# A change to a kernel

A Trainium2 kernel in raw Bass. Each change is traced through the code before it is run; then its result is given, and at the end why.

## The inputs

From the reference program:

~~~python
kernel_name = 'mk_cond_resid_d4_seqx_r4_e9dcd7'
~~~

The reference program's inputs, by name, type and shape:

~~~text
x: float32 [128, 64, 256]
itok_B_0_7: int32 [128]
condB_deltat: float32 [128]
itok_B_0_63: int32 [128]
L0_cond_weight: float32 [8, 256, 256]
L0_cond_bias: float32 [8, 256]
L1_cond_amplitudes: float32 [64]
L1_cond_frequencies: float32 [64]
L2_cond_W: float32 [64, 256, 256]
L2_cond_b: float32 [64, 256]
L3_cond_wi: float32 [1024, 256]
L3_cond_wo: float32 [256, 1024]
L3_cond_common_wi_a: float32 [16, 256]
L3_cond_common_wi_b: float32 [1024, 16]
L3_cond_common_wo_a: float32 [16, 1024]
L3_cond_common_wo_b: float32 [256, 16]
L3_cond_experts_wi_a: float32 [8, 16, 256]
L3_cond_experts_wi_b: float32 [8, 1024, 16]
L3_cond_experts_wo_a: float32 [8, 16, 1024]
L3_cond_experts_wo_b: float32 [8, 256, 16]
~~~

## The kernel

This version passes the check below. Parts that the changes do not touch are left out, as marked.

~~~python
from contextlib import ExitStack
import numpy as np
import concourse.bass as bass
from concourse import mybir
FP32 = mybir.dt.float32
F32R = mybir.dt.float32r
BF16 = mybir.dt.bfloat16
I32 = mybir.dt.int32
ALU = mybir.AluOpType
ACT = mybir.ActivationFunctionType
P = 128
BATCH, SEQ, D = 128, 64, 256
F = 1024
EXPERTS, RANK = 8, 16
CATEGORIES = 64
SPG = 4
GT = SPG * SEQ
GROUPS = BATCH // SPG
TILES = GT // P
HALVES = D // P
# ... lines 21 to 25 left out
STACK_LOWS, STACK_MIDS, STACK_ROWS = 16, 48, 96
ALPHA = 2.0
REST_PLACES = 3
# ... lines 29 to 35 left out
    return np.arange(P, dtype=np.float32).reshape(P, 1)
def cond_resid_kernel(nc, x, experts, delta_t, cats, w0, b0, amplitudes, frequencies, w2, b2, wi, wo,
# ... lines 38 to 45 left out
    with ctx:
        def sb(name, shape, dtype=FP32, stack=ctx):
            return stack.enter_context(nc.sbuf_tensor(name, shape, dtype))
        def sem(name):
            return ctx.enter_context(nc.semaphore(name))
        ident = sb("ident", [P, P])
        numbers_sb = sb("numbers_sb", [P, 1])
        wi_hi, wi_lo = (sb(f"wi_{n}", [P, HALVES, F], F32R) for n in ("hi", "lo"))
        wo_hi, wo_lo = (sb(f"wo_{n}", [P, FT, D], F32R) for n in ("hi", "lo"))
        factors = sb("factors", [P, EXPERTS, FT + HALVES, 2 * RANK], F32R)
        w0_parts = sb("w0_parts", [P, EXPERTS, PARTS, HALVES * D], BF16)
        lora_stack = sb("lora_stack", [P, EXPERTS, F + D], BF16)
        spread_sb = sb("spread_sb", [4 * RANK, STACK_ROWS], F32R)
        bias = sb("bias", [P, 2 * HALVES, BATCH])
# ... lines 60 to 90 stand in the diff
        spread_in = sb("spread_in", [4 * RANK, STACK_ROWS], FP32, scratch)
        lora_parts = sb("lora_parts", [P, PARTS, F + D], BF16, scratch)
        scratch.close()
# ... lines 94 to 100 stand in the diff
        y0_sin = sb("y0_sin", [P, HALVES, GT])
        y1 = sb("y1", [P, HALVES, GT])
# ... lines 103 to 109 stand in the diff
        stack = sb("stack", [P, GT], BF16)
        y3 = sb("y3", [P, HALVES, GT])
        ib_stage = sb("ib_stage", [P, SPG, F], BF16)
        ob_stage = sb("ob_stage", [P, SPG, D], BF16)
        hid_pair = sb("hid_pair", [P, FT, 2, GT], F32R)
        out_sb = sb("out_sb", [P, TILES, D])
        banks = [ctx.enter_context(nc.psum_tensor(f"bank{n}", [P, 512], FP32)) for n in range(8)]
        def halves(bank):
            return bank[:, :].rearrange("p (h t) -> p h t", h=HALVES)
        turn_bank = banks[0]
        front_bank = banks[1]
# ... lines 121 to 127 left out
        in_rot = sem("in_rot")
        in_ia = sem("in_ia")
        in_oa = sem("in_oa")
        in_lora_b = sem("in_lora_b")
        in_common = sem("in_common")
        in_wi = [sem("in_wi0"), sem("in_wi1")]
        in_wo = sem("in_wo")
# ... lines 135 to 137 left out
        in_w0 = [sem(f"in_w0_{i}") for i in range(EXPERTS)]
# ... lines 139 to 144 left out
        parts_saved = sem("parts_saved")
        in_stack = sem("in_stack")
        hot_cast = sem("hot_cast")
        hot_done = sem("hot_done")
        common_scaled = sem("common_scaled")
        pre_full = sem("pre_full")
        pre_high = sem("pre_high")
# ... lines 152 to 158 stand in the diff
        out_stored = sem("out_stored")
        x_turned = sem("x_turned")
        l0_full = sem("l0_full")
        l2_full = sem("l2_full")
# ... lines 163 to 187 left out
        low2_summed, low2_high, low2_split = (sem(f"low2_{n}") for n in ("summed", "high", "split"))
# ... lines 189 to 202 left out
        ob_staged = sem("ob_staged")
        factors_staged = sem("factors_staged")
        SPLIT2, SPLIT3, COPY = "two float32r parts", "three bfloat16 parts", "a copy"
        JOBS = []
# ... lines 207 to 221 stand in the diff
            how, name, n = JOBS[j]
            bank = banks[JOB_BANK[j]]
            if name == "w0":
                return bank[:, :], [w0_parts[:, n, q, :] for q in range(PARTS)]
            if name == "ia":
                return (bank[:, 0:256].rearrange("p (h e r) -> p h e r", h=HALVES, e=EXPERTS),
                        [factors[:, :, FT:FT + HALVES, RANK * q:RANK * (q + 1)].rearrange("p e h r -> p h e r")
                         for q in range(2)])
            if name == "oa":
                return (bank[:, :].rearrange("p (k e r) -> p k e r", k=4, e=EXPERTS),
                        [factors[:, :, 4 * n:4 * n + 4, RANK * q:RANK * (q + 1)].rearrange("p e k r -> p k e r")
                         for q in range(2)])
            if name == "ib":
                return bank[:, :], [lora_parts[:, q, 512 * n:512 * (n + 1)] for q in range(PARTS)]
            if name == "ob":
                return bank[:, 0:D], [lora_parts[:, q, F:F + D] for q in range(PARTS)]
            if name == "cib":
                return bank[0:RANK, :], (cib_t[:, 512 * n:512 * (n + 1)],)
            if name == "cob":
                return bank[0:RANK, 0:D], (cob_t[:, :],)
            if name == "bias":
                return bank[:, :].rearrange("p (h b) -> p h b", h=2 * HALVES), (bias[:],)
            if name == "wi":
                k, c = n % 2, slice(512 * (n // 2), 512 * (n // 2) + 512)
                return bank[:, :], (wi_hi[:, k, c], wi_lo[:, k, c])
            if name == "wo":
                t = slice(2 * n, 2 * n + 2)
                return bank[:, :].rearrange("p (k d) -> p k d", k=2), (wo_hi[:, t, :], wo_lo[:, t, :])
        SP, SCALAR, VECTOR = mybir.EngineType.SP, mybir.EngineType.Activation, mybir.EngineType.DVE
        def job_rest(j):
            columns = D if JOBS[j][1] == "ob" else 512
            return rest[:, THREES.index(j) % REST_PLACES, 0:columns]
        def group_indices(engine, which, q):
            _, values = nc.values_load_multi_w_load_instructions(
                index[0:1, which, bass.ds(SPG * q, SPG)], engines=(engine,), min_val=0,
                max_val=(EXPERTS, CATEGORIES)[which] - 1,
# ... lines 258 to 261 left out
        def _(sp):
            def load_w0(e):
                sp.dma_start(w0_nat[:, e], w0[e].rearrange("(h p) d -> p h d", p=P)).then_inc(in_w0[e], 16)
            def load_lora_b(nat, factors, t):
                sp.dma_start(nat[:, t, :].rearrange("p (e r) -> p e r", e=EXPERTS),
# ... lines 267 to 285 stand in the diff
            sp.dma_start(b0_nat[:], b0).then_inc(in_bias, 16)
# ... lines 287 to 294 stand in the diff
                load_lora_b(ib_nat, experts_wi_b, t)
# ... lines 296 to 301 stand in the diff
                             ).then_inc(w2_in[s], 16)
            def load_rotation(q):
                sp.dma_start(rotation[:], rotation_dram[:, bass.ds(GT * q, GT)].partition_broadcast(P)
# ... lines 305 to 309 left out
            categories = group_indices(SP, 1, 0)
            for s in range(SPG):
                load_w2(0, s, categories[s])
# ... lines 313 to 319 stand in the diff
            sp.dma_start(rotation_dram[1].rearrange("(b s) -> b s", s=SEQ), rot[:, 13, :]).then_inc(rot_saved, 16)
            sp.wait_ge(rot_saved, 32)
            load_rotation(0)
            sp.wait_ge(parts_saved, 16)
            for (w_part, _), row in STACK_ROW.items():
                sp.dma_start(lora_stack[row:row + RANK],
                             parts_dram[w_part].rearrange("(e r) c -> r e c", r=RANK)).then_inc(in_stack, 16)
# ... lines 327 to 352 left out
        def _(pool):
# ... lines 354 to 358 left out
            TWO_PI = 2.0 * np.pi
            ROUND = 1.5 * 2.0 ** 23
            C1 = 6.28125
# ... lines 362 to 370 stand in the diff
            for at, offset, shift in ((4, 0.0, 0.0), (5, 0.25, 0.5 * np.pi)):
                angle = 8 if at == 4 else 9
                then(nc.gpsimd.tensor_scalar(rot[:, at, :], rot[:, 3, :], float(1.0 / TWO_PI), offset, ALU.mult, ALU.add))
                then(nc.gpsimd.tensor_scalar(rot[:, 6, :], rot[:, at, :], ROUND, None, ALU.add))
                then(nc.gpsimd.tensor_scalar(rot[:, 7, :], rot[:, 6, :], -ROUND, None, ALU.add))
                before = rot[:, 3, :]
                for piece, to in ((C1, at), (C2, at), (C3, at)):
                    then(nc.gpsimd.tensor_scalar(rot[:, 6, :], rot[:, 7, :], -piece, None, ALU.mult))
                    then(nc.gpsimd.tensor_tensor(rot[:, to, :], rot[:, 6, :], before, ALU.add))
                    before = rot[:, to, :]
                then(nc.gpsimd.tensor_scalar(rot[:, 6, :], rot[:, at, :], shift, LIMIT, ALU.add, ALU.min))
                last = nc.gpsimd.tensor_scalar(rot[:, angle, :], rot[:, 6, :], -LIMIT, None, ALU.max)
                if at == 4:
                    then(last)
# ... lines 385 to 394 stand in the diff
            nc.gpsimd.tensor_tensor(rot[:, 13, :], rot[:, 2, :], rot[:, 10, :], ALU.mult).then_inc(rot_trig, 1)
            def w2_take_high(q):
                for s in range(SPG):
                    pool.wait_ge(w2_high[s], q + 1)
                    nc.gpsimd.tensor_tensor(w2_raw[:, s, :], w2_raw[:, s, :], w2_parts[:, s, 0, :],
                                            ALU.subtract).then_inc(w2_rested[s], 1)
            def w2_take_mid(q):
                for s in range(SPG):
                    pool.wait_ge(w2_mid[s], q + 1)
                    nc.gpsimd.tensor_tensor(w2_parts[:, s, 2, :], w2_raw[:, s, :], w2_parts[:, s, 1, :],
                                            ALU.subtract).then_inc(w2_split[s], 1)
# ... lines 406 to 414 left out
            w2_take_high(1)
            w2_take_mid(1)
            add_bias2(1)
            with pool.Fori(0, GROUPS - 2) as g:
                w2_take_high(g + 2)
                w2_take_mid(g + 2)
                add_bias2(g + 2)
        @block.scalar
        def _(act):
            act.dma_start(cib_nat[:], common_wi_b.rearrange("(t p) r -> p t r", p=P)).then_inc(in_common, 16)
# ... lines 425 to 438 stand in the diff
            def x_take_mid(q):
                act.wait_ge(x_rested, q + 1)
                nc.scalar.copy(x_parts[:, 1], x_rest[:]).then_inc(x_mid, 1)
            def y1_take_high(q):
                act.wait_ge(y1_done, q + 1)
                nc.scalar.copy(y1_parts[:, 0], y1[:]).then_inc(y1_high, 1)
            def y1_take_mid(q):
                act.wait_ge(y1_rested, q + 1)
                nc.scalar.copy(y1_parts[:, 1], y1_rest[:]).then_inc(y1_mid, 1)
# ... lines 448 to 451 left out
            def low_take_high(q, summed, high):
                act.wait_ge(summed, q + 1)
                nc.scalar.copy(low_pair[0:2 * RANK], low[:]).then_inc(high, 1)
            def stack_take_high(q, full, high):
                act.wait_ge(full, q + 1)
                nc.scalar.copy(stack[0:STACK_ROWS], stack_bank).then_inc(high, 1)
            def stack_take_mid(q, rested, mid):
                act.wait_ge(rested, q + 1)
                nc.scalar.copy(stack[0:STACK_MIDS], stack_rest[0:STACK_MIDS]).then_inc(mid, 1)
# ... lines 461 to 464 left out
            def w2_take_high(q, samples=range(SPG)):
                for s in samples:
                    act.wait_ge(w2_in[s], 16 * q + 16)
                    nc.scalar.copy(w2_parts[:, s, 0, :], w2_raw[:, s, :]).then_inc(w2_high[s], 1)
            def w2_take_mid(q, samples=range(SPG)):
                for s in samples:
                    act.wait_ge(w2_rested[s], q + 1)
                    nc.scalar.copy(w2_parts[:, s, 1, :], w2_raw[:, s, :]).then_inc(w2_mid[s], 1)
# ... lines 473 to 477 left out
            def stage_ib(experts_of, samples):
                for s in samples:
                    last = nc.scalar.copy(ib_stage[0:STACK_ROWS, s, :],
                                          lora_stack[0:STACK_ROWS, bass.ds(experts_of[s], 1), 0:F].rearrange("p o c -> p (o c)"))
                last.then_inc(ib_staged, len(samples))
            def body(g, middle, front):
# ... lines 484 to 492 left out
                if middle:
                    experts_of = group_indices(SCALAR, 0, n)
# ... lines 495 to 503 left out
                if front:
                    w2_take_mid(n + 1)
                if middle:
                    stage_ib(experts_of, [2, 3])
# ... lines 508 to 511 left out
                    stack_take_high(n, spread1_full, stack1_high)
                take_out(g)
                if middle:
# ... lines 515 to 537 stand in the diff
            act.wait_ge(in_stack, 16 * len(STACK_ROW))
            low_take_high(0, low1_summed, low1_high)
            w2_take_mid(1, [0, 1])
# ... lines 541 to 543 left out
            w2_take_mid(1, [2, 3])
# ... lines 545 to 550 left out
        def _(dve):
            dve.wait_ge(in_index, 32)
            nc.vector.tensor_scalar(index[:, 0, :], index_given[:, 0, :], 0, EXPERTS - 1, ALU.max, ALU.min)
            nc.vector.tensor_scalar(index[:, 1, :], index_given[:, 1, :], 0, CATEGORIES - 1, ALU.max, ALU.min
                                    ).then_inc(index_ready, 1)
            def index_rows():
                dve.wait_ge(in_bias, 64)
                dve.wait_ge(in_numbers, 16)
                nc.vector.tensor_copy(index_f[:], index_all[:]).then_inc(hot_cast, 1)
# ... lines 560 to 586 stand in the diff
                                                 w0_parts[:, bass.ds(experts_of[s], 1)].rearrange("p o k c -> p (o k c)"))
                last.then_inc(w0_staged, len(samples))
            def stage_ob(experts_of):
                for s in range(SPG):
                    last = nc.vector.tensor_copy(ob_stage[0:STACK_ROWS, s, :],
                                                 lora_stack[0:STACK_ROWS, bass.ds(experts_of[s], 1), F:F + D].rearrange("p o c -> p (o c)"))
                last.then_inc(ob_staged, 1)
            def stage_ib(experts_of):
                for s in range(SPG):
                    last = nc.vector.tensor_copy(ib_stage[0:STACK_ROWS, s, :],
                                                 lora_stack[0:STACK_ROWS, bass.ds(experts_of[s], 1), 0:F].rearrange("p o c -> p (o c)"))
                last.then_inc(ib_staged, SPG)
            def stage_factors(experts_of):
                for s in range(SPG):
                    last = nc.vector.tensor_copy(factors_stage[:, s].rearrange("p k r -> p (k r)"),
                                                 factors[:, bass.ds(experts_of[s], 1)].rearrange("p o k r -> p (o k r)"))
                last.then_inc(factors_staged, 1)
            def x_take_rest(q):
                dve.wait_ge(x_high, q + 1)
                nc.vector.tensor_tensor(x_rest[:], halves(turn_bank), x_parts[:, 0], ALU.subtract).then_inc(x_rested, 1)
# ... lines 607 to 611 left out
            def x_take_low(q):
                dve.wait_ge(x_mid, q + 1)
                nc.vector.tensor_tensor(x_parts[:, 2], x_rest[:], x_parts[:, 1], ALU.subtract).then_inc(x_split, 1)
# ... lines 615 to 623 left out
            def rotate(q):
                dve.wait_ge(rotation_in, 16 * q + 16)
                dve.wait_ge(y0_done, q + 1)
                nc.vector.tensor_tensor(y0_cos[:], y0[:], rotation[:, 0, :].unsqueeze(1).to_broadcast([P, HALVES, GT]),
                                        ALU.mult).then_inc(y0_cos_done, 1)
                nc.vector.tensor_tensor(y0_sin[:], y0[:], rotation[:, 1, :].unsqueeze(1).to_broadcast([P, HALVES, GT]),
                                        ALU.mult).then_inc(y0_sin_done, 1)
# ... lines 631 to 635 left out
            def y1_take_rest(q):
                dve.wait_ge(y1_high, q + 1)
                nc.vector.tensor_tensor(y1_rest[:], y1[:], y1_parts[:, 0], ALU.subtract).then_inc(y1_rested, 1)
            def y1_take_low(q):
                dve.wait_ge(y1_mid, q + 1)
                nc.vector.tensor_tensor(y1_parts[:, 2], y1_rest[:], y1_parts[:, 1], ALU.subtract).then_inc(y1_split, 1)
# ... lines 642 to 646 left out
            def low_take_low(q, high, split):
                dve.wait_ge(high, q + 1)
                nc.vector.tensor_tensor(low_pair[2 * RANK:4 * RANK], low[:], low_pair[0:2 * RANK], ALU.subtract
                                        ).then_inc(split, 1)
            def stack_take_rest(q, high, rested):
                dve.wait_ge(high, q + 1)
                nc.vector.tensor_tensor(stack_rest[0:STACK_MIDS], stack_bank[0:STACK_MIDS],
                                        stack[0:STACK_MIDS], ALU.subtract).then_inc(rested, 1)
            def stack_take_low(q, mid, done):
                dve.wait_ge(mid, q + 1)
                nc.vector.tensor_tensor(stack[0:STACK_LOWS], stack_rest[0:STACK_LOWS],
                                        stack[0:STACK_LOWS], ALU.subtract).then_inc(done, 1)
# ... lines 659 to 663 left out
            def y2_take_low(q):
                dve.wait_ge(y2_high, q + 1)
                nc.vector.tensor_tensor(y2_pair[:, :, 1], y2[:, bass.ds(q % 2, 1)].rearrange("p o h t -> p (o h) t"),
                                        y2_pair[:, :, 0], ALU.subtract).then_inc(y2_split, 1)
# ... lines 668 to 672 left out
            def body(g, middle, front):
# ... lines 674 to 685 left out
                if middle:
                    experts_of = group_indices(VECTOR, 0, n)
                    l2_sum(n)
                if front:
                    stage_w0(next_experts_of, [2, 3])
# ... lines 691 to 699 stand in the diff
                    l0_sum(m)
                    rotate(m)
                    rotate_sum(m)
# ... lines 703 to 705 left out
                if middle:
                    low_take_low(n, low1_high, low1_split)
                if front:
                    y1_take_rest(m)
                if middle:
                    stack_take_rest(n, stack1_high, stack1_rested)
                    stage_ob(experts_of)
                    stack_take_low(n, stack1_mid, stack1_done)
# ... lines 714 to 741 stand in the diff
            dve.wait_ge(in_stack, 16 * len(STACK_ROW))
            stage_ib(experts_of)
            l0_sum(1)
            low_sum(0, low1_full, low1_summed)
            low_take_low(0, low1_high, low1_split)
# ... lines 747 to 749 left out
            stage_ob(experts_of)
# ... lines 751 to 758 left out
        def _(pe):
            pe.wait_ge(in_ident, 16)
            def free(j):
                before = [i for i in range(j) if JOB_BANK[i] == JOB_BANK[j]]
                if before:
                    pe.wait_ge(pre_high, before[-1] + 1)
                    pe.wait_ge(pre_rest, RESTS[before[-1]])
            def turn_x(q):
                pe.wait_ge(x_in, 16 * q + 16)
                for t in range(TILES):
                    for h in range(HALVES):
                        last = nc.tensor.transpose(halves(turn_bank)[:, h, P * t:P * (t + 1)],
                                                   x_sb[:, t, P * h:P * (h + 1)], ident[:])
                last.then_inc(x_turned, 1)
            arrived = {
# ... lines 774 to 842 stand in the diff
                        count = 0
                        for w_part, a_part in PRODUCTS:
                            for k in range(HALVES):
                                c = D * k + P * h
                                last = nc.tensor.matmul(halves(front_bank)[:, h, SEQ * s:SEQ * (s + 1)],
                                                        weights[:, s, w_part, c:c + P],
                                                        parts[:, a_part, k, SEQ * s:SEQ * (s + 1)],
                                                        start=(count == 0), stop=(count == 2 * len(PRODUCTS) - 1))
                                count += 1
                last.then_inc(full, 1)
# ... lines 853 to 865 left out
            def low_products(q_tiles, first, pair):
                for s in range(SPG):
                    for k in range(q_tiles):
                        last = nc.tensor.matmul(low_bank[0:2 * RANK, 2 * SEQ * s:2 * SEQ * (s + 1)],
# ... lines 870 to 891 left out
            def hidden_lora(k):
                for i in range(2):
                    f = 2 * k + i
                    for s in range(SPG):
                        last = nc.tensor.matmul(halves(hidden_banks[k])[:, i, SEQ * s:SEQ * (s + 1)],
# ... lines 897 to 899 left out
                last.then_inc(hidden_full[k], 1)
# ... lines 901 to 906 left out
            def out_lora(g):
                pe.wait_ge(stack2_done, g + 1)
                pe.wait_ge(ob_staged, g + 1)
                for h in range(HALVES):
                    for s in range(SPG):
                        last = nc.tensor.matmul(halves(out_bank)[:, h, SEQ * s:SEQ * (s + 1)],
# ... lines 913 to 915 left out
                last.then_inc(out_full, 1)
            def turn_out(g, q):
                pe.wait_ge(y3_done, g + 1)
                pe.wait_ge(x_biased, q + 1)
                for t in range(TILES):
                    for h in range(HALVES):
                        last = nc.tensor.transpose(turn_bank[:, D * t + P * h:D * t + P * (h + 1)],
                                                   y3[:, h, P * t:P * (t + 1)], ident[:])
                last.then_inc(out_turned, 1)
            def body(g, middle, front):
# ... lines 926 to 955 left out
                if middle:
                    hidden_base(0)
                turn_out(g, m if front else GROUPS - 1)
# ... lines 959 to 968 stand in the diff
            hidden_base(0)
            pe.wait_ge(spread_ready, 1)
            spread_low(0, low1_split, spread1_full)
# ... lines 972 to 997 left out
~~~

## The check

Each version is built for the chip and then run in the instruction-level simulator with its race detector on. The run must end, and the outputs must be finite and agree with the reference within bounds. A version can fail by a data race, a semaphore race, a deadlock, NaN or inf, wrong values, a read of memory that it has not written, or a refusal by the build. The simulator fills memory that was never written with NaN and refuses most reads of bytes that still belong to an earlier tile.

## Change 1, to the kernel above

~~~diff
--- before.py
+++ after.py
@@ -60,31 +60,33 @@
         index_given = sb("index_given", [1, 2, BATCH], I32)
         index = sb("index", [1, 2, BATCH], I32)
         x_sb = sb("x_sb", [P, TILES, D])
+        x_rest = sb("x_rest", [P, HALVES, GT])
+        y2 = sb("y2", [P, 2, HALVES, GT])
         rotation = sb("rotation", [P, 2, GT])
         w2_raw = sb("w2_raw", [P, SPG, HALVES * D])
         factors_stage = sb("factors_stage", [P, SPG, FT + HALVES, 2 * RANK], F32R)
         y2_pair = sb("y2_pair", [P, HALVES, 2, GT], F32R)
         scratch = ExitStack()
         wi_nat = sb("wi_nat", [P, FT, D], FP32, scratch)
-        wo_nat = sb("wo_nat", [P, HALVES, F], FP32, scratch)
         w0_nat = sb("w0_nat", [P, EXPERTS, HALVES, D], FP32, scratch)
-        ia_nat = sb("ia_nat", [P, D], FP32, scratch)
         ib_nat = sb("ib_nat", [P, FT, P], FP32, scratch)
-        oa_nat = sb("oa_nat", [P, F], FP32, scratch)
         ob_nat = sb("ob_nat", [P, HALVES, P], FP32, scratch)
         cia = sb("cia", [RANK, D], FP32, scratch)
         cib_nat = sb("cib_nat", [P, FT, RANK], FP32, scratch)
         coa = sb("coa", [RANK, F], FP32, scratch)
         cob_nat = sb("cob_nat", [P, HALVES, RANK], FP32, scratch)
         cia2 = sb("cia2", [RANK, D], FP32, scratch)
-        coa2 = sb("coa2", [RANK, F], FP32, scratch)
         cib_t = sb("cib_t", [RANK, F], FP32, scratch)
-        cob_t = sb("cob_t", [RANK, D], FP32, scratch)
         b0_nat = sb("b0_nat", [EXPERTS, D], FP32, scratch)
         b2_nat = sb("b2_nat", [CATEGORIES, D], FP32, scratch)
         index_all = sb("index_all", [CATEGORIES, 2, BATCH], I32, scratch)
         index_f = sb("index_f", [CATEGORIES, 2, BATCH], FP32, scratch)
         one_hot = sb("one_hot", [CATEGORIES, 2, BATCH], FP32, scratch)
+        wo_nat = sb("wo_nat", [P, HALVES, F], FP32, scratch)
+        ia_nat = sb("ia_nat", [P, D], FP32, scratch)
+        oa_nat = sb("oa_nat", [P, F], FP32, scratch)
+        coa2 = sb("coa2", [RANK, F], FP32, scratch)
+        cob_t = sb("cob_t", [RANK, D], FP32, scratch)
         rest = sb("rest", [P, REST_PLACES, 512], FP32, scratch)
         rot = sb("rot", [P, 14, SEQ], FP32, scratch)
         dt_sb = sb("dt_sb", [P, 1], FP32, scratch)
@@ -94,7 +96,6 @@
         w0_stage = sb("w0_stage", [P, SPG, PARTS, HALVES * D], BF16)
         w2_parts = sb("w2_parts", [P, SPG, PARTS, HALVES * D], BF16)
         x_parts = sb("x_parts", [P, PARTS, HALVES, GT], BF16)
-        x_rest = sb("x_rest", [P, HALVES, GT])
         x_bias = sb("x_bias", [P, HALVES, GT])
         y0 = sb("y0", [P, HALVES, GT])
         y0_cos = sb("y0_cos", [P, HALVES, GT])
@@ -103,7 +104,6 @@
         y1_rest = sb("y1_rest", [P, HALVES, GT])
         y1_parts = sb("y1_parts", [P, PARTS, HALVES, GT], BF16)
         y1_bias = sb("y1_bias", [P, HALVES, GT])
-        y2 = sb("y2", [P, 2, HALVES, GT])
         low = sb("low", [2 * RANK, GT])
         low_pair = sb("low_pair", [4 * RANK, GT], F32R)
         stack_rest = sb("stack_rest", [P, GT])
@@ -152,7 +152,6 @@
         pre_rest = sem("pre_rest")
         pre_mid = sem("pre_mid")
         pre_low = sem("pre_low")
-        pre_low_pool = sem("pre_low_pool")
         x_in = sem("x_in")
         rotation_in = sem("rotation_in")
         w2_in = [sem(f"w2_in{s}") for s in range(SPG)]
@@ -207,15 +206,14 @@
         W0, WI, WO = ([(how, name, n) for n in range(count)] for how, name, count in
                       ((SPLIT3, "w0", EXPERTS), (SPLIT2, "wi", 4), (SPLIT2, "wo", FT // 2)))
         JOBS += [W0[0], (COPY, "cib", 0), W0[1], (COPY, "cib", 1), (COPY, "cob", 0)]
-        JOBS += [WI[0], W0[2], WI[1], WI[2], W0[3], WI[3], WO[0], W0[4], (COPY, "bias", 0), WO[1], W0[5], (SPLIT2, "ia", 0)]
-        JOBS += [(SPLIT2, "oa", 0), WO[2], W0[6], (SPLIT2, "oa", 1), W0[7]]
-        JOBS += [(SPLIT3, "ib", 0), (SPLIT3, "ib", 1), (SPLIT3, "ob", 0), WO[3]]
-        JOB_BANK = [j % 8 for j in range(len(JOBS))]
-        JOB_BANK[-2:] = [1, 2]
+        JOBS += [WI[0], W0[2], WI[1], WI[2], W0[3], WI[3], W0[4], (COPY, "bias", 0), W0[5], W0[6], W0[7]]
+        JOBS += [(SPLIT3, "ib", 0), (SPLIT3, "ib", 1), (SPLIT3, "ob", 0)]
+        EARLY = len(JOBS)
+        JOBS += [WO[0], WO[1], WO[2], WO[3], (SPLIT2, "oa", 0), (SPLIT2, "oa", 1), (SPLIT2, "ia", 0)]
+        JOB_BANK = [j % 8 if j < 16 else 2 + (j - 16) % 6 for j in range(len(JOBS))]
         def job(name, n=0):
             return [i for i, (_, *which) in enumerate(JOBS) if which == [name, n]][0]
         THREES = [j for j in range(len(JOBS)) if JOBS[j][0] == SPLIT3]
-        POOL_LOWS, VECTOR_LOWS = THREES[-5:], THREES[:-5]
         RESTS = [sum(JOBS[i][0] != COPY for i in range(j + 1)) for j in range(len(JOBS))]
         MID_LAG, LOW_LAG = 1, 2
         def job_views(j):
@@ -267,19 +265,18 @@
                              factors[:, P * t:P * (t + 1), :].rearrange("e p r -> p e r")).then_inc(in_lora_b, 16)
             sp.dma_start(ident[:], identity).then_inc(in_ident, 16)
             load_w0(0)
+            sp.dma_start(dt_sb[:], delta_t.rearrange("(b o) -> b o", o=1)).then_inc(in_rot, 16)
+            sp.dma_start(rot[:, 0, :], amplitudes.partition_broadcast(P)).then_inc(in_rot, 16)
+            sp.dma_start(rot[:, 1, :], frequencies.partition_broadcast(P)).then_inc(in_rot, 16)
             for half in range(2):
                 t = slice(4 * half, 4 * half + 4)
                 sp.dma_start(wi_nat[:, t], wi.rearrange("(t p) d -> p t d", p=P)[:, t]).then_inc(in_wi[half], 16)
             sp.dma_start(index_given[:, 0, :], experts.rearrange("(o b) -> o b", o=1)).then_inc(in_index, 16)
             sp.dma_start(index_given[:, 1, :], cats.rearrange("(o b) -> o b", o=1)).then_inc(in_index, 16)
             load_w0(1)
-            sp.dma_start(dt_sb[:], delta_t.rearrange("(b o) -> b o", o=1)).then_inc(in_rot, 16)
-            sp.dma_start(rot[:, 0, :], amplitudes.partition_broadcast(P)).then_inc(in_rot, 16)
-            sp.dma_start(rot[:, 1, :], frequencies.partition_broadcast(P)).then_inc(in_rot, 16)
             sp.dma_start(numbers_sb[:], numbers).then_inc(in_numbers, 16)
             sp.dma_start(spread_in[:], spread).then_inc(in_spread, 16)
             load_w0(2)
-            sp.dma_start(wo_nat[:], wo.rearrange("(t p) f -> p t f", p=P)).then_inc(in_wo, 16)
             load_w0(3)
             sp.dma_start(index_all[:, 0, :], experts.partition_broadcast(CATEGORIES)).then_inc(in_bias, 16)
             sp.dma_start(index_all[:, 1, :], cats.partition_broadcast(CATEGORIES)).then_inc(in_bias, 16)
@@ -287,8 +284,6 @@
             sp.dma_start(b2_nat[:], b2).then_inc(in_bias, 16)
             load_w0(4)
             load_w0(5)
-            sp.dma_start(ia_nat[:], experts_wi_a.rearrange("e r d -> (e r) d")).then_inc(in_ia, 16)
-            sp.dma_start(oa_nat[:], experts_wo_a.rearrange("e r f -> (e r) f")).then_inc(in_oa, 16)
             load_w0(6)
             load_w0(7)
             for t in range(FT):
@@ -296,6 +291,9 @@
             for t in range(HALVES):
                 load_lora_b(ob_nat, experts_wo_b, t)
             sp.dma_start(x_sb[:], x_rows[0]).then_inc(x_in, 16)
+            sp.dma_start(wo_nat[:], wo.rearrange("(t p) f -> p t f", p=P)).then_inc(in_wo, 16)
+            sp.dma_start(ia_nat[:], experts_wi_a.rearrange("e r d -> (e r) d")).then_inc(in_ia, 16)
+            sp.dma_start(oa_nat[:], experts_wo_a.rearrange("e r f -> (e r) f")).then_inc(in_oa, 16)
             def load_w2(q, s, category):
                 sp.dma_start(w2_raw[:, s, :].rearrange("p (h d) -> p h d", h=HALVES),
                              w2[bass.ds(category, 1)].rearrange("o (h p) d -> p (o h) d", p=P)
@@ -313,7 +311,7 @@
             load_x(1)
             sp.wait_ge(pre_high, job("ob") + 1)
             sp.wait_ge(pre_mid, len(THREES))
-            sp.wait_ge(pre_low_pool, len(POOL_LOWS))
+            sp.wait_ge(pre_low, len(THREES))
             sp.dma_start(parts_dram.rearrange("q p c -> p q c"), lora_parts[:]).then_inc(parts_saved, 16)
             sp.wait_ge(rot_trig, 1)
             sp.dma_start(rotation_dram[0].rearrange("(b s) -> b s", s=SEQ), rot[:, 12, :]).then_inc(rot_saved, 16)
@@ -362,9 +360,6 @@
             C2 = float(np.float32(np.round((TWO_PI - C1) * 2.0 ** 21) / 2.0 ** 21))
             C3 = float(np.float32(TWO_PI - C1 - C2))
             LIMIT = 3.1415925
-            pool.wait_ge(in_common, 64)
-            nc.gpsimd.tensor_scalar(cia2[:], cia[:], ALPHA, 1.0, ALU.mult, ALU.mult)
-            nc.gpsimd.tensor_scalar(coa2[:], coa[:], ALPHA, 1.0, ALU.mult, ALU.mult).then_inc(common_scaled, 1)
             pool.wait_ge(in_rot, 48)
             nc.gpsimd.tensor_tensor(rot[:, 2, :], rot[:, 0, :], dt_sb[:, 0:1].to_broadcast([P, SEQ]), ALU.pow)
             then(nc.gpsimd.tensor_tensor(rot[:, 3, :], rot[:, 1, :], dt_sb[:, 0:1].to_broadcast([P, SEQ]), ALU.mult))
@@ -385,10 +380,6 @@
             last.then_inc(rot_angles, 1)
             pool.wait_ge(in_spread, 16)
             nc.gpsimd.tensor_scalar(spread_sb[:], spread_in[:], ALPHA, 1.0, ALU.mult, ALU.mult).then_inc(spread_ready, 1)
-            for i in POOL_LOWS:
-                pool.wait_ge(pre_mid, THREES.index(i) + 1)
-                parts = job_views(i)[1]
-                nc.gpsimd.tensor_tensor(parts[2], job_rest(i), parts[1], ALU.subtract).then_inc(pre_low_pool, 1)
             pool.wait_ge(rot_sines, 1)
             then(nc.gpsimd.tensor_tensor(rot[:, 4, :], rot[:, 2, :], rot[:, 11, :], ALU.mult))
             nc.gpsimd.tensor_scalar(rot[:, 12, :], rot[:, 4, :], 1.0, None, ALU.add)
@@ -425,14 +416,21 @@
             act.dma_start(cob_nat[:], common_wo_b.rearrange("(t p) r -> p t r", p=P)).then_inc(in_common, 16)
             act.dma_start(cia[:], common_wi_a).then_inc(in_common, 16)
             act.dma_start(coa[:], common_wo_a).then_inc(in_common, 16)
-            for j, (how, name, n) in enumerate(JOBS):
-                bank, parts = job_views(j)
-                act.wait_ge(pre_full, j + 1)
-                nc.scalar.copy(parts[0], bank).then_inc(pre_high, 1)
-                for i in THREES:
-                    if i + MID_LAG == j or (j == len(JOBS) - 1 and i + MID_LAG > j):
-                        act.wait_ge(pre_rest, RESTS[i])
-                        nc.scalar.copy(job_views(i)[1][1], job_rest(i)).then_inc(pre_mid, 1)
+            def take_jobs(first, last):
+                for j in range(first, last):
+                    how, name, n = JOBS[j]
+                    if (name, n) == ("wi", 0):
+                        act.wait_ge(in_common, 64)
+                        nc.scalar.mul(cia2[:], cia[:], ALPHA)
+                        nc.scalar.mul(coa2[:], coa[:], ALPHA).then_inc(common_scaled, 1)
+                    bank, parts = job_views(j)
+                    act.wait_ge(pre_full, j + 1)
+                    nc.scalar.copy(parts[0], bank).then_inc(pre_high, 1)
+                    for i in THREES:
+                        if i + MID_LAG == j or (j == EARLY - 1 and i + MID_LAG > j):
+                            act.wait_ge(pre_rest, RESTS[i])
+                            nc.scalar.copy(job_views(i)[1][1], job_rest(i)).then_inc(pre_mid, 1)
+            take_jobs(0, EARLY)
             def x_take_high(q):
                 act.wait_ge(x_turned, q + 1)
                 nc.scalar.copy(x_parts[:, 0], halves(turn_bank)).then_inc(x_high, 1)
@@ -515,23 +513,30 @@
                     stack_take_mid(n, stack1_rested, stack1_mid)
                 if front:
                     y1_take_mid(m)
-            act.wait_ge(pre_full, len(JOBS))
+            act.wait_ge(pre_full, EARLY)
             act.wait_ge(index_ready, 1)
             act.sem_inc(out_taken, 1)
             act.sem_inc(out_stored, 16)
             x_take_high(0)
+            w2_take_high(0, [0])
             x_take_mid(0)
             act.wait_ge(rot_angles, 1)
             nc.scalar.activation(rot[:, 10, :], rot[:, 8, :], ACT.Sin)
             nc.scalar.activation(rot[:, 11, :], rot[:, 9, :], ACT.Sin).then_inc(rot_sines, 1)
-            w2_take_high(0)
-            w2_take_mid(0)
+            w2_take_high(0, [1, 2, 3])
+            take_jobs(EARLY, EARLY + 2)
+            w2_take_mid(0, [0, 1])
+            take_jobs(EARLY + 2, EARLY + 4)
             y1_take_high(0)
+            w2_take_mid(0, [2, 3])
             x_take_high(1)
             y1_take_mid(0)
+            take_jobs(EARLY + 4, EARLY + 6)
             x_take_mid(1)
+            take_jobs(EARLY + 6, len(JOBS))
             y2_take_high(0)
             w2_take_high(1)
+            act.wait_ge(pre_full, len(JOBS))
             act.wait_ge(rot_saved, 32)
             act.wait_ge(parts_saved, 16)
             act.wait_ge(spread_ready, 1)
@@ -560,27 +565,27 @@
                 dve.wait_ge(hot_cast, 1)
                 nc.vector.tensor_scalar(one_hot[:], index_f[:], numbers_sb[0:CATEGORIES, 0:1], None, ALU.is_equal
                                         ).then_inc(hot_done, 1)
-            for j, (how, name, n) in enumerate(JOBS):
-                if (name, n) == ("wo", 0):
-                    index_rows()
-                if how != COPY:
-                    bank, parts = job_views(j)
-                    dve.wait_ge(pre_high, j + 1)
-                if how == SPLIT2:
-                    nc.vector.tensor_tensor(parts[1], bank, parts[0], ALU.subtract).then_inc(pre_rest, 1)
-                if how == SPLIT3:
-                    order = THREES.index(j)
-                    if order >= REST_PLACES:
-                        before = order - REST_PLACES
-                        dve.wait_ge(pre_low, min(before + 1, len(VECTOR_LOWS)))
-                        if THREES[before] in POOL_LOWS:
-                            dve.wait_ge(pre_low_pool, POOL_LOWS.index(THREES[before]) + 1)
-                    nc.vector.tensor_tensor(job_rest(j), bank, parts[0], ALU.subtract).then_inc(pre_rest, 1)
-                for i in VECTOR_LOWS:
-                    if i + LOW_LAG == j:
-                        dve.wait_ge(pre_mid, THREES.index(i) + 1)
-                        parts = job_views(i)[1]
-                        nc.vector.tensor_tensor(parts[2], job_rest(i), parts[1], ALU.subtract).then_inc(pre_low, 1)
+            def take_jobs(first, last):
+                for j in range(first, last):
+                    how, name, n = JOBS[j]
+                    if (name, n) == ("wi", 3):
+                        index_rows()
+                    if how != COPY:
+                        bank, parts = job_views(j)
+                        dve.wait_ge(pre_high, j + 1)
+                    if how == SPLIT2:
+                        nc.vector.tensor_tensor(parts[1], bank, parts[0], ALU.subtract).then_inc(pre_rest, 1)
+                    if how == SPLIT3:
+                        order = THREES.index(j)
+                        if order >= REST_PLACES:
+                            dve.wait_ge(pre_low, order - REST_PLACES + 1)
+                        nc.vector.tensor_tensor(job_rest(j), bank, parts[0], ALU.subtract).then_inc(pre_rest, 1)
+                    for i in THREES:
+                        if i + LOW_LAG == j or (j == EARLY - 1 and i + LOW_LAG > j):
+                            dve.wait_ge(pre_mid, THREES.index(i) + 1)
+                            parts = job_views(i)[1]
+                            nc.vector.tensor_tensor(parts[2], job_rest(i), parts[1], ALU.subtract).then_inc(pre_low, 1)
+            take_jobs(0, EARLY)
             def stage_w0(experts_of, samples=range(SPG)):
                 for s in samples:
                     last = nc.vector.tensor_copy(w0_stage[:, s].rearrange("p k c -> p (k c)"),
@@ -691,9 +696,9 @@
                 if middle:
                     y2_take_low(n)
                 low_sum(g, low2_full, low2_summed)
+                low_take_low(g, low2_high, low2_split)
                 if middle:
                     stage_factors(experts_of)
-                low_take_low(g, low2_high, low2_split)
                 stack_take_rest(g, stack2_high, stack2_rested)
                 stack_take_low(g, stack2_mid, stack2_done)
                 if front:
@@ -714,28 +719,33 @@
                 if front:
                     y1_take_low(m)
             experts_of = group_indices(VECTOR, 0, 0)
-            dve.wait_ge(pre_full, len(JOBS))
+            dve.wait_ge(pre_full, EARLY)
             x_take_rest(0)
-            dve.wait_ge(pre_high, len(JOBS))
-            dve.wait_ge(pre_rest, RESTS[-1])
+            dve.wait_ge(pre_high, EARLY)
             dve.wait_ge(pre_mid, len(THREES))
-            dve.wait_ge(pre_low, len(VECTOR_LOWS))
-            dve.wait_ge(pre_low_pool, POOL_LOWS.index(job("w0", EXPERTS - 1)) + 1)
+            dve.wait_ge(pre_low, len(THREES))
             stage_w0(experts_of)
             x_take_low(0)
             x_add_bias(0)
-            stage_factors(experts_of)
+            take_jobs(EARLY, EARLY + 2)
             l0_sum(0)
             rotate(0)
             rotate_sum(0)
+            take_jobs(EARLY + 2, EARLY + 4)
             y1_take_rest(0)
             x_take_rest(1)
             y1_take_low(0)
+            take_jobs(EARLY + 4, EARLY + 6)
             x_add_bias(1)
             x_take_low(1)
+            take_jobs(EARLY + 6, len(JOBS))
+            dve.wait_ge(pre_high, len(JOBS))
+            dve.wait_ge(pre_rest, RESTS[-1])
+            stage_factors(experts_of)
             stage_w0(group_indices(VECTOR, 0, 1))
             l2_sum(0)
             y2_take_low(0)
+            dve.wait_ge(pre_full, len(JOBS))
             dve.wait_ge(rot_saved, 32)
             dve.wait_ge(parts_saved, 16)
             dve.wait_ge(spread_ready, 1)
@@ -774,69 +784,72 @@
                 "ia": (in_ia, 16), "oa": (in_oa, 16), "ib": (in_lora_b, 16 * (FT + HALVES)), "cib": (in_common, 64),
                 "wo": (in_wo, 16), "bias": (in_bias, 64),
             }
-            for j, (how, name, n) in enumerate(JOBS):
-                bank = banks[JOB_BANK[j]]
-                if j == len(JOBS) - 2:
-                    last_there = max(i for i in range(j) if JOB_BANK[i] == 0)
-                    pe.wait_ge(pre_high, last_there + 1)
-                    pe.wait_ge(pre_rest, RESTS[last_there])
-                    turn_x(0)
-                free(j)
-                if name in arrived and n == 0:
-                    pe.wait_ge(*arrived[name])
-                if name == "w0":
-                    pe.wait_ge(in_w0[n], 16)
-                    for k in range(HALVES):
+            def fill_banks(first, last):
+                for j in range(first, last):
+                    how, name, n = JOBS[j]
+                    bank = banks[JOB_BANK[j]]
+                    free(j)
+                    if name in arrived and n == 0:
+                        pe.wait_ge(*arrived[name])
+                    if name == "w0":
+                        pe.wait_ge(in_w0[n], 16)
+                        for k in range(HALVES):
+                            for h in range(HALVES):
+                                last = nc.tensor.transpose(bank[:, D * k + P * h:D * k + P * (h + 1)],
+                                                           w0_nat[:, n, h, P * k:P * (k + 1)], ident[:])
+                    if name == "ia":
                         for h in range(HALVES):
-                            last = nc.tensor.transpose(bank[:, D * k + P * h:D * k + P * (h + 1)],
-                                                       w0_nat[:, n, h, P * k:P * (k + 1)], ident[:])
-                if name == "ia":
-                    for h in range(HALVES):
-                        last = nc.tensor.transpose(bank[:, P * h:P * (h + 1)], ia_nat[:, P * h:P * (h + 1)], ident[:])
-                if name == "oa":
-                    for i in range(4):
-                        t = 4 * n + i
-                        last = nc.tensor.transpose(bank[:, P * i:P * (i + 1)], oa_nat[:, P * t:P * (t + 1)], ident[:])
-                if name == "ib":
-                    for i in range(4):
-                        last = nc.tensor.transpose(bank[:, P * i:P * (i + 1)], ib_nat[:, 4 * n + i, :], ident[:])
-                if name == "ob":
-                    for h in range(HALVES):
-                        last = nc.tensor.transpose(bank[:, P * h:P * (h + 1)], ob_nat[:, h, :], ident[:])
-                if name == "cib":
-                    for i in range(4):
-                        last = nc.tensor.transpose(bank[0:RANK, P * i:P * (i + 1)], cib_nat[:, 4 * n + i, :], ident[:])
-                if name == "cob":
-                    for h in range(HALVES):
-                        last = nc.tensor.transpose(bank[0:RANK, P * h:P * (h + 1)], cob_nat[:, h, :], ident[:])
-                if name == "bias":
-                    pe.wait_ge(hot_done, 1)
-                    for layer, (table, rows) in enumerate(((b0_nat, EXPERTS), (b2_nat, CATEGORIES))):
+                            last = nc.tensor.transpose(bank[:, P * h:P * (h + 1)], ia_nat[:, P * h:P * (h + 1)], ident[:])
+                    if name == "oa":
+                        for i in range(4):
+                            t = 4 * n + i
+                            last = nc.tensor.transpose(bank[:, P * i:P * (i + 1)], oa_nat[:, P * t:P * (t + 1)], ident[:])
+                    if name == "ib":
+                        for i in range(4):
+                            last = nc.tensor.transpose(bank[:, P * i:P * (i + 1)], ib_nat[:, 4 * n + i, :], ident[:])
+                    if name == "ob":
                         for h in range(HALVES):
-                            c = BATCH * (HALVES * layer + h)
-                            last = nc.tensor.matmul(bank[:, c:c + BATCH], table[0:rows, P * h:P * (h + 1)],
-                                                    one_hot[0:rows, layer, :], start=True, stop=True)
-                if name == "wi":
-                    k, half = n % 2, n // 2
-                    pe.wait_ge(in_wi[half], 16)
-                    if n == 0:
-                        pe.wait_ge(common_scaled, 1)
-                        pe.wait_ge(pre_high, job("cob") + 1)
-                    nc.tensor.matmul(bank[:, :], cia2[:, P * k:P * (k + 1)], cib_t[:, 512 * half:512 * half + 512],
-                                     start=True, stop=True, skip_group_check=True)
-                    for i in range(4):
-                        last = nc.tensor.matmul(bank[:, P * i:P * (i + 1)], wi_nat[:, 4 * half + i, P * k:P * (k + 1)],
-                                                ident[:], start=False, stop=True, skip_group_check=True)
-                if name == "wo":
-                    for i in range(2):
-                        t = 2 * n + i
-                        nc.tensor.matmul(bank[:, D * i:D * (i + 1)], coa2[:, P * t:P * (t + 1)], cob_t[:],
+                            last = nc.tensor.transpose(bank[:, P * h:P * (h + 1)], ob_nat[:, h, :], ident[:])
+                    if name == "cib":
+                        for i in range(4):
+                            last = nc.tensor.transpose(bank[0:RANK, P * i:P * (i + 1)], cib_nat[:, 4 * n + i, :], ident[:])
+                    if name == "cob":
+                        for h in range(HALVES):
+                            last = nc.tensor.transpose(bank[0:RANK, P * h:P * (h + 1)], cob_nat[:, h, :], ident[:])
+                    if name == "bias":
+                        pe.wait_ge(hot_done, 1)
+                        for layer, (table, rows) in enumerate(((b0_nat, EXPERTS), (b2_nat, CATEGORIES))):
+                            for h in range(HALVES):
+                                c = BATCH * (HALVES * layer + h)
+                                last = nc.tensor.matmul(bank[:, c:c + BATCH], table[0:rows, P * h:P * (h + 1)],
+                                                        one_hot[0:rows, layer, :], start=True, stop=True)
+                    if name == "wi":
+                        k, half = n % 2, n // 2
+                        pe.wait_ge(in_wi[half], 16)
+                        if n == 0:
+                            pe.wait_ge(common_scaled, 1)
+                            pe.wait_ge(pre_high, job("cob") + 1)
+                        nc.tensor.matmul(bank[:, :], cia2[:, P * k:P * (k + 1)], cib_t[:, 512 * half:512 * half + 512],
                                          start=True, stop=True, skip_group_check=True)
-                        for h in range(HALVES):
-                            last = nc.tensor.matmul(bank[:, D * i + P * h:D * i + P * (h + 1)],
-                                                    wo_nat[:, h, P * t:P * (t + 1)], ident[:],
-                                                    start=False, stop=True, skip_group_check=True)
-                last.then_inc(pre_full, 1)
+                        for i in range(4):
+                            last = nc.tensor.matmul(bank[:, P * i:P * (i + 1)], wi_nat[:, 4 * half + i, P * k:P * (k + 1)],
+                                                    ident[:], start=False, stop=True, skip_group_check=True)
+                    if name == "wo":
+                        for i in range(2):
+                            t = 2 * n + i
+                            nc.tensor.matmul(bank[:, D * i:D * (i + 1)], coa2[:, P * t:P * (t + 1)], cob_t[:],
+                                             start=True, stop=True, skip_group_check=True)
+                            for h in range(HALVES):
+                                last = nc.tensor.matmul(bank[:, D * i + P * h:D * i + P * (h + 1)],
+                                                        wo_nat[:, h, P * t:P * (t + 1)], ident[:],
+                                                        start=False, stop=True, skip_group_check=True)
+                    last.then_inc(pre_full, 1)
+            fill_banks(0, EARLY - 1)
+            last_there = max(i for i in range(EARLY) if JOB_BANK[i] == 0)
+            pe.wait_ge(pre_high, last_there + 1)
+            pe.wait_ge(pre_rest, RESTS[last_there])
+            turn_x(0)
+            fill_banks(EARLY - 1, EARLY)
             def per_sample(weights, parts, full):
                 for h in range(HALVES):
                     for s in range(SPG):
@@ -959,10 +972,13 @@
                 if middle:
                     spread_low(n, low1_split, spread1_full)
                     hidden_base(1)
+            fill_banks(EARLY, EARLY + 2)
             l0(0)
             pe.wait_ge(x_biased, 1)
             turn_x(1)
+            fill_banks(EARLY + 2, EARLY + 6)
             l2(0)
+            fill_banks(EARLY + 6, len(JOBS))
             pe.wait_ge(y2_done, 1)
             l0(1)
             low1(0)
~~~

### Trace

1. The diff, hunk by hunk.
 - SBUF: `x_rest` and `y2` move in front of `scratch`; `wo_nat`, `ia_nat`, `oa_nat`, `coa2`, `cob_t` move later inside it.
 - Semaphores: `pre_low_pool` goes.
 - `JOBS` is reordered and split by `EARLY`; `JOB_BANK` is recomputed; the Pool's share of the low parts goes.
 - SP: the dt, amplitude and frequency loads come earlier; the wo, ia and oa loads come later; the `lora_parts` store waits on `pre_low`.
 - Pool: the `cia2`/`coa2` scaling and the low loop go.
 - ACT: `take_jobs(first, last)`, with the scaling; late jobs are interleaved with group 0 and 1 work.
 - DVE: the same split; all lows are done here; `stage_factors` moves in the prologue and in `body`.
 - PE: `fill_banks(first, last)`, interleaved with `l0`, `turn_x` and `l2`.

2. Space. Bytes per partition in front of `scratch`, with the 6144 moved in, come to 120708. Scratch sums to 45696 through `one_hot`, 64128 through `cob_t`, and 81924 through `lora_parts`. The peak is 202632, against about 208 KiB (212992) usable by the Trainium skill's SBUF page. It fits by about 10 KiB.

3. Overlays after `scratch.close()`, relative to its base: `w0_stage` 0..12288, `w2_parts` ..24576, `x_parts` ..27648, `x_bias` ..29696, then `y0`, `y0_cos`, `y0_sin` ..35840, `y1` ..37888, `y1_rest` ..39936, `y1_parts` ..43008, `y1_bias` ..45056, `low` from 45056. `wo_nat` starts at 45696. Does prologue work overwrite a late job's source? The tensors written before the late jobs end stop at 45056, so they lie only over `wi_nat` through `one_hot`. ACT and DVE both pass `wait_ge(pre_full, EARLY)` first, which covers PE's reads of those. `low` and later tensors come after `pre_full` at `len(JOBS)`. This closes.

4. Scaling on ACT. `act.wait_ge(in_common, 64)` covers all four loads. PE's wi job 0 waits `common_scaled` at 1, set by the second multiply. ACT reaches this block after jobs 0 to 4, whose PE sides do not need `common_scaled`, so no cycle arises. The factor 2.0 is exact.

5. Job list by hand: 0 w0_0, 1 cib0, 2 w0_1, 3 cib1, 4 cob, 5 wi0, 6 w0_2, 7 wi1, 8 wi2, 9 w0_3, 10 wi3, 11 w0_4, 12 bias, 13 w0_5, 14 w0_6, 15 w0_7, 16 ib0, 17 ib1, 18 ob; `EARLY` = 19; 19 to 22 wo, 23 and 24 oa, 25 ia. That is 26 jobs, as before. Banks: 16→2, 17→3, 18→4, 19→5, 20→6, 21→7, 22→2, 23→3, 24→4, 25→5. Late jobs avoid banks 0 and 1, which `turn_x` and `per_sample` use. `free(j)` waits on `pre_high` and `pre_rest` of the preceding user. For bank 0 `last_there` is 8, waited before `turn_x(0)`. The banks close.

6. `THREES` = 0, 2, 6, 9, 11, 13, 14, 15, 16, 17, 18, eleven entries. ACT mids: `if i + MID_LAG == j or (j == EARLY - 1 and i + MID_LAG > j)`. At j = 0 nothing. At j = 10, i = 9. At j = 18, i = 17 by the first clause and i = 18 by the second, so `pre_mid` reaches 11. Is the loop over `THREES` also run in the late calls? Yes: `take_jobs(EARLY, EARLY + 2)` starts at j = 19, and i = 18 satisfies 18 + 1 == 19. The mid of "ob" is copied a second time and `pre_mid` becomes 12.

7. DVE lows, lag 2: at j = 18, i = 16 by the first clause, 17 and 18 by the second; `pre_low` is 11. In the late call j = 19 matches i = 17 and j = 20 matches i = 18. Both lows are written again and `pre_low` ends at 13. Before the change the flush stood at the last job, so no later j could repeat it.

8. Do the repeats alter values? `job_rest(17)` uses place 9 % 3 = 0 and `job_rest(18)` place 1. No later SPLIT3 job refills `rest`, and its bytes, 64128..70272, are under `hid_pair`, written only later. The repeats write the same numbers, so the values stay right.

9. Who reads those bytes meanwhile? For 17 and 18 the destinations are `lora_parts[:, 2, 512:1024]`, `lora_parts[:, 1, F:F + D]` and `lora_parts[:, 2, F:F + D]`. SP waits `pre_high` at 19, `pre_mid` at 11 and `pre_low` at 11, then issues `sp.dma_start(parts_dram..., lora_parts[:]).then_inc(parts_saved, 16)`, which reads all of `lora_parts`. Those thresholds are met by the first pass, so the read may be running when the second writes come.

10. Does any wait hold the second writes behind that DMA? ACT, between the flush and j = 19: `pre_full`, `index_ready`, `x_turned`, `w2_in`, `x_rested`, `rot_angles`, then `pre_full` at 20 and `pre_rest` at `RESTS[18]`. DVE, before its repeats: `pre_full`, `pre_high`, `pre_mid`, `pre_low`, the x split waits, then `pre_high` at 20 and 21. None is `parts_saved`. Both engines wait for `parts_saved` at 16 only after their last `take_jobs`. The reverse order is also absent: SP needs only 11, so the repeats need not be done when the DMA starts. The Trainium skill's DMA page makes the full completion increment the evidence that a transfer has landed, and nobody has it here.

11. Could PE link them? Job 19 waits `in_wo`, plus bank 5's earlier job 13. The wo load is issued before the parts store on SP, so its arrival says nothing of that store. The omitted SP lines cannot make ACT or DVE wait for that store's end before the repeats.

12. Remaining places. Does ACT's repeat collide with DVE's reading of the mid? The first low of 18 precedes `x_take_rest(0)`, which ACT awaited through `x_rested`; the second comes after `pre_high` at 21, which follows ACT's repeat. Extra counts on `pre_mid` and `pre_low` meet no wait with a threshold above 11. Late factors: `stage_factors` follows `pre_high` and `pre_rest` for every job. PE's fills and the interleaved consumers advance in matching order, with no cycle in the printed lines.

13. Forecast: the build should fit and the values would agree, but the second writes of `lora_parts` by ACT and DVE are unordered against the SP store that reads it. This holds on every schedule, so the race detector is expected to stop the run.

Verdict before the run: it fails with a data race (chance of passing: 4 in 100).

### Result

The version failed with a data race.

~~~text
RaceCondition: Single-core race (core 0)
WRITE(lora_parts) without proper synchronization with prior op READ(lora_parts) that updates parts_saved to 16, but this WRITE only waited on parts_saved >= 0. The prior op is SDMA packets on HWDGE queue of SP (qSPDynamicHW) engines 0,1,2,3,4,5,6,7,8,9,10,11,12,13,14,15 (#41 on engine 0).
Prior Instruction I-123 :  SP DMACopy wait:S[pre_low]>=11 out=[dt.bfloat16@parts_scratch_set:[[1280, 128], [163840, 3], [1, 1280]]] in=[dt.bfloat16@lora_parts_set:[[3840, 128], [1280, 3], [1, 1280]]] queue=qSPDynamicHW mode=Copy oob_is_err=True cce_op=AluOpType.bypass single_packet=False ant_dge_precooked=True  update:S[parts_saved]+=16
Current Instruction I-505 : ACT TensorCopy wait:S[pre_rest]>=15 out=[dt.bfloat16@lora_parts_set+2304:[[3840, 128], [1, 256]]] in=[dt.float32@rest_set+512:[[1536, 128], [1, 256]]]  update:S[pre_mid]++1
~~~

## Trying a fix

Steps 6 to 10 found this. I-505 is the repeated ACT mid of "ob" (job 18) at j = 19, waiting `pre_rest` >= 15; I-123 is the `parts_saved` store reading `lora_parts`. Both lag clauses need confining to early jobs; the DVE repeats at 19 and 20 need it too.

~~~diff
--- before.py
+++ after.py
@@ -428,5 +428,5 @@
                     nc.scalar.copy(parts[0], bank).then_inc(pre_high, 1)
                     for i in THREES:
-                        if i + MID_LAG == j or (j == EARLY - 1 and i + MID_LAG > j):
+                        if min(i + MID_LAG, EARLY - 1) == j:
                             act.wait_ge(pre_rest, RESTS[i])
                             nc.scalar.copy(job_views(i)[1][1], job_rest(i)).then_inc(pre_mid, 1)
@@ -582,5 +582,5 @@
                         nc.vector.tensor_tensor(job_rest(j), bank, parts[0], ALU.subtract).then_inc(pre_rest, 1)
                     for i in THREES:
-                        if i + LOW_LAG == j or (j == EARLY - 1 and i + LOW_LAG > j):
+                        if min(i + LOW_LAG, EARLY - 1) == j:
                             dve.wait_ge(pre_mid, THREES.index(i) + 1)
                             parts = job_views(i)[1]
~~~

Capping the lag at `EARLY - 1` keeps every early match and the flush at j = 18, and matches nothing from 19 on. `pre_mid` and `pre_low` then both end at 11, the highest count any printed wait asks. No space changes, and the late interleaving stays. The risk left is an ordering or overlay fault that the first race hid; the printed waits show none, but left-out lines could hold one. Chance of passing: 88 in 100.

The patched version passed the check.

The run confirms that capping both lag tests removes the fault; the patched version was not run on a chip. This is a cure: the late calls no longer write `lora_parts`, and no overlap or part of the change is given up. Waiting for `parts_saved` before the late jobs would order the repeats too, but hold that work back. The DVE hunk was not tested alone, so its need rests on the code.

## Why change 1 failed

The rule that decides the case, which the message applies: an engine's write to bytes that a DMA reads must be ordered either before that DMA is issued or, for instance through its completion semaphore, after it has completed. The Trainium skill's page on DMA likewise takes the full increment as completion.

Before the change one loop ran over all of `JOBS`. ACT's flush stood at the last job, so no later j could match, and each low was made once, by DVE or Pool.

Only the checker objects: `rest` places 0 and 1 are not refilled before the repeats, so they rewrite identical bytes. That is read from the code; not run on a chip.

The trace in hindsight. The forecast before the run was right. Step 6 decided it by finding 18 + 1 == 19, and steps 9 and 10 showed no `parts_saved` wait in front.

Step 7 is false in "Before the change the flush stood at the last job": that held for ACT's mids. DVE had only `if i + LOW_LAG == j` over `VECTOR_LOWS`, with no flush, and Pool made the last five lows.

The space and overlay sums recount correctly, 202632 included. Step 10's claim for DVE rested partly on the left-out body of `x_add_bias`. The results do not settle the DVE repeats separately. The patched version's pass supports the space, bank and deadlock closures in the simulator.

To carry over. When a loop with lagged work and a flush at its end is cut into several calls, run the first iterations after the cut and check that the lag test does not repeat what the flush did. Then check who may already be reading those bytes.
